# A change to a kernel

A Trainium2 kernel in Tile. Each change is traced through the code before it is run; then its result is given, and at the end why.

## The inputs

From the reference program:

~~~python
kernel_name = 'mk_adj_preln_d2_adj_512_3f3451'
def setup_inputs(seed: int = 0):
    np.random.seed(seed)
    _w = jnp.asarray
    def _rec_inputs():
        import jax
        import jax.numpy as jnp
        _gk = jax.random.key(seed)
        x = -0.0002928 + 1 * jax.random.normal(jax.random.fold_in(_gk, 1), (32, 512, 512), jnp.float32)
        _a = jax.random.bernoulli(jax.random.fold_in(_gk, 2), 0.0078125, (512, 512))
        _af = _a.astype(jnp.float32)
        adj = _af
        return x, adj
    x, adj = _rec_inputs()
    def _L0_gnn_setup():
        import jax, jax.numpy as jnp
        import numpy as np
        B, N, D, H = (4, 2048, 512, 8)
        HD = D // H
        key = jax.random.key(seed)
        ks = jax.random.split(key, 10)
        x = jax.random.normal(ks[0], (B, N, D), dtype=jnp.float32)
        adj = (jax.random.uniform(ks[1], (N, N)) < 0.1).astype(jnp.float32)
        s = 1.0 / np.sqrt(D)
        Wq = jax.random.normal(ks[2], (D, D), dtype=jnp.float32) * s
        Wk = jax.random.normal(ks[3], (D, D), dtype=jnp.float32) * s
        Wv = jax.random.normal(ks[4], (D, D), dtype=jnp.float32) * s
        Wo = jax.random.normal(ks[5], (D, D), dtype=jnp.float32) * s
        bq = jnp.zeros((D,), jnp.float32)
        bk = jnp.zeros((D,), jnp.float32)
        bv = jnp.zeros((D,), jnp.float32)
        bo = jnp.zeros((D,), jnp.float32)
        return {'x': x, 'adj': adj, 'Wq': Wq, 'bq': bq, 'Wk': Wk, 'bk': bk, 'Wv': Wv, 'bv': bv, 'Wo': Wo, 'bo': bo}
    _L0_gnn_all = _L0_gnn_setup()
    _L0_gnn_in = {k: v for k, v in _L0_gnn_all.items() if k in ('Wq', 'bq', 'Wk', 'bk', 'Wv', 'bv', 'Wo', 'bo', )}
    del _L0_gnn_all
    def _L1_gnn_setup():
        import jax, jax.numpy as jnp
        import numpy as np
        ALPHA = 0.2
        key = jax.random.key(seed)
        k0, k1, k2, k3 = jax.random.split(key, 4)
        B, N, C, F = (64, 1024, 512, 512)
        x = jax.random.normal(k0, (B, N, C), dtype=jnp.float32)
        W = jax.random.normal(k1, (C, F), dtype=jnp.float32) * (1.414 / np.sqrt(C + F))
        a = jax.random.normal(k2, (2 * F, 1), dtype=jnp.float32) * (1.414 / np.sqrt(2 * F + 1))
        beta = jnp.ones((1,), dtype=jnp.float32)
        mask = (jax.random.uniform(k3, (N, N)) < 0.3).astype(jnp.float32)
        return {'x': x, 'W': W, 'a': a, 'beta': beta, 'mask': mask}
    _L1_gnn_all = _L1_gnn_setup()
    _L1_gnn_in = {k: v for k, v in _L1_gnn_all.items() if k in ('W', 'a', 'beta', )}
    del _L1_gnn_all
    return {
        "x": x,
        "adj": adj,
        "L0_gnn_Wq": _L0_gnn_in["Wq"],
        "L0_gnn_bq": _L0_gnn_in["bq"],
        "L0_gnn_Wk": _L0_gnn_in["Wk"],
        "L0_gnn_bk": _L0_gnn_in["bk"],
        "L0_gnn_Wv": _L0_gnn_in["Wv"],
        "L0_gnn_bv": _L0_gnn_in["bv"],
        "L0_gnn_Wo": _L0_gnn_in["Wo"],
        "L0_gnn_bo": _L0_gnn_in["bo"],
        "L1_gnn_W": _L1_gnn_in["W"],
        "L1_gnn_a": _L1_gnn_in["a"],
        "L1_gnn_beta": _L1_gnn_in["beta"],
    }
~~~

## The kernel

This version passes the check below.

~~~python
from contextlib import ExitStack
import concourse.bass as bass
import concourse.tile as tile
from concourse import mybir
from concourse.bass import ts
from concourse.masks import make_identity
from concourse._compat import with_exitstack
F32 = mybir.dt.float32
BF16 = mybir.dt.bfloat16
I32 = mybir.dt.int32
AF = mybir.ActivationFunctionType
ALU = mybir.AluOpType
AX = mybir.AxisListType
BY_HAND = {
    mybir.EngineType.PE, mybir.EngineType.DVE, mybir.EngineType.Pool, mybir.EngineType.Activation,
}
P = 128
HD = 64
NEG = -1e9
EPS = 1e-5
ALPHA = 0.2
BIG = 3.0e38
VS = 2.0 ** 60
RMAX = 2.0 ** 60
H = 256
A11, A12, NA22, S1, S2, S3, S4 = range(7)
def product(nc, out, lhsT, rhs, start=True, stop=True, onto=False):
    for s in range(0, out.shape[0], HD):
        nc.tensor.matmul(
            out[s : s + HD], lhsT[:, s : s + HD], rhs, start=start, stop=stop, skip_group_check=onto
        )
def bcast_rows(ap, n):
    return bass.AP(tensor=ap.tensor, offset=ap.offset, ap=[[0, P], [1, n]])
@with_exitstack
def kernel_body(
    ctx: ExitStack,
    tc: tile.TileContext,
    x: bass.AP,
    adj: bass.AP,
    Wq: bass.AP,
    bq: bass.AP,
    Wk: bass.AP,
    bk: bass.AP,
    Wv: bass.AP,
    bv: bass.AP,
    Wo: bass.AP,
    bo: bass.AP,
    W: bass.AP,
    a: bass.AP,
    beta: bass.AP,
    out: bass.AP,
):
    nc = tc.nc
    B, N, D = x.shape
    T = N // P
    C = D // P
    NP = D // P
    const = ctx.enter_context(tc.tile_pool(name="const", bufs=1))
    def ctile(shape, name, dt=F32):
        return const.tile(shape, dt, name=name, tag=name)
    wq, wk, wv, wo = (ctile([P, 7, 2, H], n) for n in ("wq", "wk", "wv", "wo"))
    w1 = ctile([P, C, D], "w1")
    mhalf = ctile([P, T], "mhalf")
    nc.gpsimd.memset(mhalf, -0.5)
    ident = ctile([P, P], "ident")
    make_identity(nc, ident)
    ones = ctile([P, P], "ones")
    nc.gpsimd.memset(ones, 1.0)
    bq_c, bk_c, bv_c = ctile([P, C], "bq_c"), ctile([P, C], "bk_c"), ctile([P, C], "bv_c")
    for dst, src in ((bq_c, bq), (bk_c, bk), (bv_c, bv)):
        nc.gpsimd.dma_start(
            dst, bass.AP(tensor=src.tensor, offset=src.offset, ap=[[1, P], [P, C]]),
            allow_slow_non_contiguous=True,
        )
    beta_b = ctile([P, 1], "beta_b")
    nc.gpsimd.dma_start(beta_b, bcast_rows(beta, 1))
    adjT = ctile([P, T, N], "adjT", BF16)
    nmT = ctile([P, T, N], "nmT", BF16)
    edge8 = ctile([P, N], "edge8")
    wa1_r, wa2_r = ctile([P, D], "wa1_r"), ctile([P, D], "wa2_r")
    c_row = ctile([P, D], "c_row")
    fin = ctile([P, T, 2], "fin")
    dmax = ctile([P, 2, T], "dmax")
    rsum = ctile([P, B, NP], "rsum")
    bad = ctile([P, T], "bad")
    flag = ctile([1, 1], "flag", I32)
    dram = ctx.enter_context(tc.tile_pool(name="dram", bufs=2, space=bass.MemoryType.DRAM))
    def as_row(dst, col, name, mix=False):
        d = dram.tile([N], F32, name=f"row_{name}", tag="row")
        if mix:
            nc.sync.dma_start(d.rearrange("(p t) -> p t", t=T), col)
        else:
            nc.sync.dma_start(d.rearrange("(t p) -> p t", p=P), col, allow_slow_non_contiguous=True)
        nc.sync.dma_start(dst, d.unsqueeze(0).to_broadcast([P, N]))
    def mixed(ap):
        return ap.rearrange("p (q t) -> p t q", t=T)
    nc.vector.memset(fin, 0.0)
    nc.vector.memset(dmax, 0.0)
    fast = ExitStack()
    work = fast.enter_context(tc.tile_pool(name="work", bufs=2))
    psum = fast.enter_context(tc.tile_pool(name="psum", bufs=1, space=bass.MemoryType.PSUM))
    def wtile(shape, name, tag, bufs, dt=F32):
        return work.tile(shape, dt, name=name, tag=tag, bufs=bufs)
    clock = {"pe": 0.0, "dve": 0.0}
    spare, ends = [], []
    def run_spare(i):
        _, ready, cost, fn = spare.pop(i)
        clock["dve"] = max(clock["dve"], ready) + cost
        fn()
    def pe(us):
        clock["pe"] += us
        till = clock["pe"] + 0.4
        while True:
            fits = [i for i, (_, t, cost, _) in enumerate(spare) if max(clock["dve"], t) + cost <= till]
            due = [i for i, (_, t, _) in enumerate(ends) if t <= till]
            if due:
                ends.pop(due[0])[2]()
            elif fits:
                run_spare(fits[0])
            else:
                return
    def dve(us):
        clock["dve"] = max(clock["dve"], clock["pe"]) + us
    def later(key, wait, cost, fn):
        spare.append((key, max(clock["dve"], clock["pe"]) + wait, cost, fn))
    def then(key, fn):
        ends.append((key, clock["dve"], fn))
    def need(key):
        while True:
            mine = [i for i, e in enumerate(ends) if e[0] == key]
            todo = [i for i, e in enumerate(spare) if e[0] == key]
            if mine:
                ends.pop(mine[0])[2]()
            elif todo:
                run_spare(todo[0])
            else:
                return
    adj_sb = []
    def load_adj():
        for t in range(T):
            r = wtile([P, N], f"adj_{t}", "at", 4)
            nc.sync.dma_start(r, adj[ts(t, P), :])
            adj_sb.append(r)
    def edges():
        e0 = wtile([P, T], "e0", "e0", 1)
        for t in range(T):
            nc.vector.tensor_reduce(e0[:, t : t + 1], adj_sb[t], axis=AX.X, op=ALU.max)
        nc.vector.tensor_scalar(e0, e0, 0.0, HD ** -0.5, op0=ALU.not_equal, op1=ALU.mult)
        as_row(edge8, e0, "e0")
    def masks():
        for k, tag in enumerate(("x", "po", "pd", "s")):
            p = psum.tile([P, N], F32, name=f"pa_{k}", tag=tag)
            for t in range(T):
                nc.tensor.transpose(p[:, ts(t, P)], adj_sb[t][:, ts(k, P)], ident)
            nc.scalar.copy(mixed(adjT[:, k, :]), p.rearrange("p (t q) -> p t q", t=T))
        def mask(k):
            m = wtile([P, N], f"m_{k}", "y", 3)
            nc.vector.tensor_scalar(m, edge8, -(HD ** 0.5), 1.0, op0=ALU.mult, op1=ALU.add)
            m_ = m.rearrange("p (t q) -> p t q", t=T)
            nc.vector.tensor_tensor(m_, mixed(adjT[:, k, :]), m_, op=ALU.max)
            nc.vector.tensor_scalar(nmT[:, k, :], m, -NEG, NEG, op0=ALU.mult, op1=ALU.add)
        def other(t):
            sq = wtile([P, N], f"sq_{t}", "y", 3)
            nc.vector.scalar_tensor_tensor(sq, adj_sb[t], -1.0, adj_sb[t], op0=ALU.add, op1=ALU.mult)
            nc.vector.tensor_reduce(
                bad[:, t : t + 1], sq, axis=AX.X, op=ALU.max, apply_absolute_value=True
            )
        for k in range(T):
            later("nm", 1.0, 1.9, lambda k=k: mask(k))
        for t in range(T):
            later("bad", 1.0, 1.4, lambda t=t: other(t))
    def load_blocks(w, ap, name, queue):
        a21 = wtile([P, 2, H], f"a21_{name}", "hn", 4)
        for dst, r, c in ((w[:, A11], 0, 0), (w[:, NA22], 1, 1), (a21, 0, 1), (w[:, A12], 1, 0)):
            queue.dma_start(dst, ap[ts(r, H), ts(c, H)].rearrange("(c p) f -> p c f", p=P))
        return a21
    def combine(eng, w, a21, scale=None):
        if scale is not None:
            for t in (w[:, A11], w[:, A12], w[:, NA22], a21):
                eng.tensor_scalar(t, t, scale, 1.0, op0=ALU.mult, op1=ALU.mult)
        eng.tensor_tensor(w[:, S1], a21, w[:, NA22], op=ALU.add)
        eng.tensor_tensor(w[:, S2], w[:, S1], w[:, A11], op=ALU.subtract)
        eng.tensor_tensor(w[:, S3], w[:, A11], a21, op=ALU.subtract)
        eng.tensor_tensor(w[:, S4], w[:, A12], w[:, S2], op=ALU.subtract)
        eng.tensor_scalar(w[:, NA22], w[:, NA22], -1.0, 1.0, op0=ALU.mult, op1=ALU.mult)
    def value_row(a21, bvr):
        nc.gpsimd.dma_start(c_row, bcast_rows(bo, D))
        p = psum.tile([P, D], F32, name="pc", tag="x")
        for c in range(C):
            for o, blocks in enumerate(((wo[:, A11], wo[:, A12]), (a21, wo[:, NA22]))):
                product(
                    nc, p[:, ts(o, H)], bvr[:, c, :], blocks[c // 2][:, c % 2, :],
                    start=c == 0 and o == 0, stop=c == C - 1 and o == 1,
                )
        nc.vector.tensor_add(c_row, c_row, p)
        combine(nc.gpsimd, wo, a21)
    def row_constants():
        wa = wtile([P, 2, C], "wa", "wa", 1)
        def dot(g, c, ar):
            scr = wtile([P, D], f"scr_{g}_{c}", "y", 3)
            nc.vector.tensor_tensor_reduce(
                scr, w1[:, c, :], ar, 1.0, 0.0,
                op0=ALU.mult, op1=ALU.add, accum_out=wa[:, g, c : c + 1],
            )
            if c == C - 1:
                as_row((wa1_r, wa2_r)[g], wa[:, g, :], f"wa{g}")
        for g in range(2):
            ar = wtile([P, D], f"a_{g}", "s1", 1)
            nc.gpsimd.dma_start(ar, bass.AP(tensor=a.tensor, offset=a.offset + g * D, ap=[[0, P], [1, D]]))
            for c in range(C):
                later("wa", 4.0, 0.75, lambda g=g, c=c, ar=ar: dot(g, c, ar))
    def stats(src, name, mv):
        st = wtile([P, 6], f"st_{name}", "st", 4)
        nc.vector.bn_stats(st, src)
        nc.vector.bn_aggr(mv, st)
    def root(rstd, mv):
        nc.vector.tensor_scalar_add(rstd, mv[:, :, 1], EPS)
        nc.gpsimd.tensor_tensor(rstd, rstd, mhalf[:, : rstd.shape[1]], op=ALU.pow)
    def load(b):
        xs = []
        for t in range(T):
            r = wtile([P, D], f"x_{b}_{t}", "x", 4)
            nc.sync.dma_start(r, x[b, ts(t, P), :])
            xs.append(r)
        return xs
    def norm0(b, xs, wait=30.0, more=10.0):
        mv = wtile([P, T, 2], f"mv0_{b}", "mv0", 2)
        rstd = wtile([P, T], f"rs0_{b}", "rs0", 2)
        def first(t):
            stats(xs[t], f"a{b}_{t}", mv[:, t, :])
            if t == T - 1:
                root(rstd, mv)
                for u in range(T):
                    later(("x", b), more, 0.55, lambda u=u: second(u))
        def second(t):
            nc.vector.tensor_scalar(
                xs[t], xs[t], mv[:, t, 0:1], rstd[:, t : t + 1], op0=ALU.subtract, op1=ALU.mult
            )
        for t in range(T):
            later(("x", b), wait, 0.95, lambda t=t: first(t))
    def pair(b, name, p, tag, bufs):
        return wtile([P, 2, N], f"{name}_{b}_{p}", tag, bufs)
    def block(pairs, k):
        i, j = divmod(k, 2)
        return pairs[i][:, :, ts(j, H)]
    def combos(b, name, pairs):
        b11, b12, b21, b22 = (block(pairs, k) for k in range(4))
        t2, t3 = (wtile([P, 2, H], f"{name}{i}_{b}", "T", 5) for i in (2, 3))
        nc.gpsimd.tensor_tensor(t3, b22, b12, op=ALU.subtract)
        nc.gpsimd.tensor_tensor(b12, b12, b11, op=ALU.subtract)
        nc.gpsimd.tensor_tensor(t2, b22, b12, op=ALU.subtract)
        return {"b11": b11, "b21": b21, "b22": b22, "t1": b12, "t2": t2, "t3": t3}
    def fourth(b, name, B):
        B["t4"] = wtile([P, 2, H], f"{name}4_{b}", "T", 5)
        nc.gpsimd.tensor_tensor(B["t4"], B["t2"], B["b21"], op=ALU.subtract)
    def turn(b, st):
        xs = st["x"]
        need(("x", b))
        h = [pair(b, "hT", i, "hP", 2) for i in range(2)]
        def turned(p, c):
            for t in range(T):
                nc.tensor.transpose(p[:, ts(t, P)], xs[t][:, ts(c, P)], ident)
        for c, tag in ((2, "po"), (3, "x")):
            p = psum.tile([P, N], F32, name=f"pn{c}_{b}", tag=tag)
            turned(p, c)
            nc.scalar.activation(h[1][:, c - 2, :], p, AF.Relu)
        p = psum.tile([P, 2, N], F32, name=f"pn0_{b}", tag="s")
        for c in range(2):
            turned(p[:, c, :], c)
        nc.scalar.activation(h[0], p, AF.Relu)
        pe(2.4)
        st["hT"] = combos(b, "tT", h)
    def seven(name, w, B, tokens, one, two, scale=1.0, more=None):
        def times(p, a, bl, start, onto=False):
            for m in range(2):
                for c in range(2):
                    wb, hb = w[:, a, c, :], B[bl][:, c, :]
                    lhsT, rhs = (hb, wb) if tokens else (wb, hb)
                    product(
                        nc, p[:, ts(m, H)], lhsT[:, ts(m, P)], rhs,
                        start=start and m == 0 and c == 0, stop=m == 1 and c == 1, onto=onto,
                    )
            pe(1.73)
        def tile1(tag):
            return psum.tile([P, N], F32, name=f"{tag}_{name}", tag=tag)
        x_ = tile1("x")
        times(x_, A11, "b11", True)
        y_ = tile1("y")
        nc.scalar.copy(y_, x_)
        yield
        qz = psum.tile([P, 2, N], F32, name=f"qz_{name}", tag="qz")
        z_ = qz[:, 1, :]
        times(qz[:, 0, :], S1, "t1", True)
        q_ = wtile([P, N], f"q5_{name}", "q5", 1)
        nc.scalar.activation(q_, qz[:, 0, :], AF.Copy, scale=scale)
        if more:
            more(q_)
        yield
        times(y_, S2, "t2", False, onto=True)
        nc.scalar.copy(z_, y_)
        yield
        times(x_, A12, "b21", False, onto=True)
        one(0, 0, x_)
        yield
        times(z_, S3, "t3", False, onto=True)
        two(1, 1, z_, q_)
        yield
        times(y_, S4, "b22", False, onto=True)
        two(0, 1, y_, q_)
        yield
        times(z_, NA22, "t4", False, onto=True)
        one(1, 0, z_)
    def halves(p):
        return p[:, 0:H], p[:, H:]
    def proj_q(b, st):
        q = st["qT"] = [wtile([P, N], f"qT_{b}_{f}", "qT", 4) for f in range(C)]
        def one(i, k, p):
            for m, ph in enumerate(halves(p)):
                f = 2 * i + m
                nc.vector.scalar_tensor_tensor(
                    q[f][:, ts(k, H)], ph, bq_c[:, f : f + 1], edge8[:, ts(k, H)],
                    op0=ALU.add, op1=ALU.mult,
                )
                dve(0.4)
        def two(i, k, p, r):
            for m, (ph, rh) in enumerate(zip(halves(p), halves(r))):
                f = 2 * i + m
                qh = q[f][:, ts(k, H)]
                nc.vector.scalar_tensor_tensor(
                    qh, ph, bq_c[:, f : f + 1], rh, op0=ALU.add, op1=ALU.add
                )
                dve(0.4)
                nc.gpsimd.tensor_tensor(qh, qh, edge8[:, ts(k, H)], op=ALU.mult)
        return seven(f"q{b}", wq, st["hT"], False, one, two)
    def proj_k(b, st):
        kT = st["kT"] = [wtile([P, N], f"kT_{b}_{f}", "kT", 4) for f in range(C)]
        def one(i, k, p):
            for m, ph in enumerate(halves(p)):
                f = 2 * i + m
                nc.scalar.activation(
                    kT[f][:, ts(k, H)], ph, AF.Identity, bias=bk_c[:, f : f + 1]
                )
        def two(i, k, p, r):
            for m, (ph, rh) in enumerate(zip(halves(p), halves(r))):
                f = 2 * i + m
                nc.vector.scalar_tensor_tensor(
                    kT[f][:, ts(k, H)], ph, bk_c[:, f : f + 1], rh, op0=ALU.add, op1=ALU.add
                )
                dve(0.4)
        return seven(f"k{b}", wk, st["hT"], False, one, two)
    def quarter(p):
        return p.rearrange("p (t f) -> p t f", t=2)
    def proj_v(b, st):
        v = st["v"] = [pair(b, "v", i, "vP", 2) for i in range(2)]
        def one(i, k, p):
            nc.scalar.copy(v[k][:, :, ts(i, H)], quarter(p))
        def two(i, k, p, r):
            nc.vector.tensor_tensor(v[k][:, :, ts(i, H)], quarter(p), quarter(r), op=ALU.add)
            dve(0.75)
        return seven(f"v{b}", wv, st["hT"], True, one, two)
    def scores(b, j, k, st, tag):
        if tag == "xy":
            ps = [psum.tile([P, N], F32, name=f"ps{s}_{b}_{j}_{k}", tag=tag[s]) for s in range(2)]
        else:
            p = psum.tile([P, 2, N], F32, name=f"ps_{b}_{j}_{k}", tag=tag)
            ps = [p[:, s, :] for s in range(2)]
        for s in range(2):
            rows = slice(s * HD, (s + 1) * HD)
            nc.tensor.matmul(
                ps[s], st["kT"][j][rows, ts(k, P)], st["qT"][j][rows, :], start=True, stop=True
            )
        pe(0.87)
        e = wtile([P, 2, N], f"e_{b}_{j}_{k}", "e", 4)
        if tag == "xy":
            for s in range(2):
                nc.vector.tensor_tensor(e[:, s, :], ps[s], nmT[:, k, :], op=ALU.add)
            dve(1.38)
        else:
            nc.vector.tensor_tensor(
                e, p, nmT[:, k, :].unsqueeze(1).to_broadcast([P, 2, N]), op=ALU.add
            )
            dve(1.2)
        st["e"][j].append(e)
        def rest():
            nc.scalar.activation(e, e, AF.Exp)
            if k == 1:
                st["es"][j] = wtile([P, 2, N], f"es_{b}_{j}", "es", 1)
            if k:
                one, es = (st["e"][j][0] if k == 1 else st["es"][j]), st["es"][j]
                for s in range(2):
                    nc.gpsimd.tensor_tensor(es[:, s, :], one[:, s, :], e[:, s, :], op=ALU.add)
        if k < T - 1:
            rest()
        else:
            then("e", rest)
    def values(b, j, st):
        need("rd")
        need("e")
        po = st["po"] = psum.tile([P, N], F32, name=f"po_{b}_{j}", tag="po")
        e, v = st["e"][j], st["v"]
        for k in range(T):
            for s in range(2):
                nc.tensor.matmul(
                    po[s * HD : (s + 1) * HD, :],
                    v[k // 2][:, k % 2, (2 * j + s) * HD : (2 * j + s + 1) * HD],
                    e[k][:, s, :], start=k == 0, stop=k == T - 1,
                )
        pd = st["pd"] = psum.tile([P, N], F32, name=f"pd_{b}_{j}", tag="pd")
        for s in range(2):
            nc.tensor.matmul(
                pd[s * HD : (s + 1) * HD, :], ones[:, :HD], st["es"][j][:, s, :], start=True, stop=True
            )
        pe(4.5)
        if j % 2 == 0:
            st["o"].append(pair(b, "oT", j // 2, "oP", 3))
        nc.scalar.copy(st["o"][j // 2][:, j % 2, :], po)
    def finish(b, j, st):
        def divide():
            o = st["o"][j // 2][:, j % 2, :]
            rd = wtile([P, N], f"rd_{b}_{j}", "rd", 1)
            nc.vector.reciprocal(rd, st["pd"])
            def rest():
                junk = wtile([P, N], f"rj_{b}_{j}", "rj", 1, BF16)
                nc.scalar.activation(junk, rd, AF.Copy, accum_out=rsum[:, b, j : j + 1])
                nc.gpsimd.tensor_tensor(o, o, rd, op=ALU.mult)
            then("rd", rest)
        later("rd", 0.0, 3.4, divide)
    def residual(b, st, i, tag="x1", bufs=3):
        r = pair(b, "x1", i, tag, bufs)
        nc.sync.dma_start(r, x[b, ts(i, H), :].rearrange("(t p) f -> p t f", p=P))
        for t in range(2):
            nc.gpsimd.tensor_tensor(r[:, t, :], r[:, t, :], c_row, op=ALU.add)
        st["x1"].append(r)
    def out_proj(b, st):
        x1 = st["x1"]
        st["mv"] = wtile([P, T, 2], f"mv1_{b}", "mv1", 2)
        st["s12"] = wtile([P, 2, T], f"s12_{b}", "s12", 2)
        st["hn"] = [None] * T
        def add(i, k, p):
            r = x1[k][:, :, ts(i, H)]
            nc.vector.scalar_tensor_tensor(r, quarter(p), 1.0 / VS, r, op0=ALU.mult, op1=ALU.add)
            dve(0.75)
        def one(i, k, p):
            add(i, k, p)
            if i == 1:
                norm1(b, st, (0, 1))
        def two(i, k, p, r):
            add(i, k, p)
            if i == 0:
                norm1(b, st, (2, 3))
        def more(q_):
            for i in (1, 0):
                r = x1[1][:, :, ts(i, H)]
                nc.gpsimd.tensor_tensor(r, r, quarter(q_), op=ALU.add)
        return seven(f"w{b}", wo, st["oT"], True, one, two, 1.0 / VS, more)
    def norm1(b, st, rows):
        key = ("hn", b)
        mv = st["mv"][:, rows[0] : rows[-1] + 1, :]
        rstd = wtile([P, 2], f"rs1_{b}_{rows[0]}", "rs1", 2)
        def first(i):
            t = rows[i]
            stats(st["x1"][t // 2][:, t % 2, :], f"b{b}_{t}", mv[:, i, :])
            if i:
                root(rstd, mv)
                later(key, 2.5, 0.4, second)
        def second():
            nb = wtile([P, 2], f"nb_{b}_{rows[0]}", "nb", 2)
            nc.vector.scalar_tensor_tensor(nb, mv[:, :, 0], -1.0, rstd, op0=ALU.mult, op1=ALU.mult)
            def rest():
                for i, t in enumerate(rows):
                    hn = wtile([P, D], f"hn_{b}_{t}", "hn", 4)
                    nc.scalar.activation(
                        hn, st["x1"][t // 2][:, t % 2, :], AF.Relu,
                        bias=nb[:, i : i + 1], scale=rstd[:, i : i + 1],
                    )
                    st["hn"][t] = hn
                    for g, r in ((0, wa1_r), (1, wa2_r)):
                        later(key, 1.2 + i, 0.8, lambda t=t, g=g, r=r: third(t, g, r))
            then(key, rest)
        def third(t, g, r):
            scr = wtile([P, D], f"scr_{b}_{t}_{g}", "y", 3)
            nc.vector.tensor_tensor_reduce(
                scr, st["hn"][t], r, 1.0, 0.0, op0=ALU.mult, op1=ALU.add,
                accum_out=st["s12"][:, g, t : t + 1],
            )
            st["dots"] += 1
            if st["dots"] == 2 * T:
                logits(b, st)
        for i in range(2):
            later(key, 0.0, 0.95, lambda i=i: first(i))
    def logits(b, st):
        s12 = st["s12"]
        row = wtile([P, N], f"s1_{b}", "s1", 1)
        as_row(row, s12[:, 0, :], f"s1_{b}", mix=True)
        def rest(k):
            z = wtile([P, N], f"at_{b}_{k}", "at", 4)
            nc.vector.scalar_tensor_tensor(
                z, row, s12[:, 1, k : k + 1], adjT[:, k, :], op0=ALU.add, op1=ALU.mult
            )
            nc.vector.scalar_tensor_tensor(z, z, ALPHA, z, op0=ALU.mult, op1=ALU.max)
            st["at"].append(z)
            def summed():
                nc.scalar.activation(z, z, AF.Exp)
                if k == 1:
                    st["as"] = wtile([P, N], f"as_{b}", "as", 1)
                    nc.gpsimd.tensor_tensor(st["as"], st["at"][0], z, op=ALU.add)
                elif k > 1:
                    nc.gpsimd.tensor_tensor(st["as"], st["as"], z, op=ALU.add)
            then(("at", b), summed)
        for k in range(T):
            later(("at", b), 4.5, 1.6, lambda k=k: rest(k))
    def diagonal(b, st):
        need(("hn", b))
        need(("at", b))
        pd = psum.tile([P, T, HD], F32, name=f"pe_{b}", tag="x")
        for t in range(T):
            product(nc, pd[:, t, :], mixed(st["as"])[:, t, :], ones[:, :HD], start=True, stop=True)
        pe(0.25)
        bd = wtile([P, T], f"bd_{b}", "bd", 2)
        nc.vector.tensor_scalar(bd, pd[:, :, 0], beta_b, 1.0, op0=ALU.mult, op1=ALU.mult)
        rd = wtile([P, T], f"rd1_{b}", "rd1", 2)
        nc.vector.reciprocal(rd, pd[:, :, 0])
        st["rd1"] = rd
        for k in range(T):
            d = mixed(st["at"][k])[:, k, :]
            nc.vector.scalar_tensor_tensor(d, ident, bd[:, k : k + 1], d, op0=ALU.mult, op1=ALU.add)
        dve(2.0)
        nc.vector.scalar_tensor_tensor(fin, st["mv"], 0.0, fin, op0=ALU.mult, op1=ALU.add)
        nc.vector.tensor_tensor(dmax[:, 0, :], dmax[:, 0, :], pd[:, :, 0], op=ALU.max)
        nc.vector.tensor_tensor(dmax[:, 1, :], dmax[:, 1, :], rd, op=ALU.max)
    def gather(b, c, st):
        p = psum.tile([P, N], F32, name=f"pg_{b}_{c}", tag="xy"[c % 2])
        for k in range(T):
            product(
                nc, p, st["hn"][k][:, ts(c, P)], st["at"][k], start=k == 0, stop=k == T - 1
            )
        pe(3.43)
        if c % 2 == 0:
            st["g"].append(pair(b, "gT", c // 2, "hP", 2))
        g = st["g"][c // 2][:, c % 2, :]
        nc.scalar.copy(g.rearrange("p (t q) -> p t q", t=T), mixed(p))
        st["gT"].append(g)
    def final(b, t, st):
        p = psum.tile([P, D], F32, name=f"py_{b}_{t}", tag="xy"[t % 2])
        for c in range(C):
            product(
                nc, p, st["gT"][c][:, ts(t, P)], w1[:, c, :], start=c == 0, stop=c == C - 1
            )
        pe(3.43)
        r = st["rd1"][:, t : t + 1]
        y = wtile([P, D], f"y_{b}_{t}", "y", 3)
        nc.scalar.activation(y, p, AF.Exp, scale=r)
        nc.vector.tensor_scalar(y, y, 1.0, -1.0, op0=ALU.min, op1=ALU.add)
        nc.vector.scalar_tensor_tensor(y, p, r, y, op0=ALU.mult, op1=ALU.max)
        dve(1.9)
        nc.gpsimd.tensor_tensor(y, y, st["x1"][t // 2][:, t % 2, :], op=ALU.add)
        nc.sync.dma_start(out[b, ts(t, P), :], y)
    states = {}
    def new_state(b):
        states[b] = {
            "x": load(b), "e": [[] for _ in range(NP)], "es": {}, "o": [], "x1": [], "at": [], "g": [], "gT": [],
            "dots": 0,
        }
        norm0(b, states[b]["x"], *((36.0, 6.0) if b > 1 else (6.0, 2.0)))
    def unit(b, j):
        s = states.get(b)
        done = (b, j - 1) if j else (b - 1, NP - 1)
        if done[0] in states:
            values(*done, states[done[0]])
        if s is not None and j < NP:
            for k, tag in enumerate(("s", "xy", "qz", "s")):
                scores(b, j, k, s, tag)
        if done[0] in states:
            finish(*done, states[done[0]])
    def step(b):
        cur, nxt = states.get(b), states.get(b + 1)
        prev, old = states.get(b - 1), states.get(b - 2)
        def run(pieces):
            for _ in pieces:
                pass
        def V():
            run(proj_v(b, cur))
        def G():
            for c in range(C):
                gather(b - 2, c, old)
        def Y():
            for t in range(T):
                final(b - 2, t, old)
        def turned():
            turn(b + 1, nxt)
            if b + 2 < B:
                new_state(b + 2)
        def W():
            fourth(b - 1, "uT", prev["oT"])
            run(out_proj(b - 1, prev))
        def K():
            fourth(b + 1, "tT", nxt["hT"])
            run(proj_k(b + 1, nxt))
        def U():
            need("rd")
            prev["oT"] = combos(b - 1, "uT", prev["o"])
        parts = {
            "V": V, "D": lambda: diagonal(b - 2, old), "G": G, "Y": Y, "N": turned, "W": W,
            "K": K, "U": U, "r": lambda: residual(b - 1, prev, 0, *(("e", 4) if b == B else ())),
            "R": lambda: residual(b - 1, prev, 1, *(("e", 4) if b == B else ())),
            "Q": lambda: run(proj_q(b + 1, nxt)),
            "c": lambda: value_row(ao, bvr), "w": row_constants,
        }
        order = {
            0: "0V1N2c3wKQ", 1: "0VU1r2NRW3KQ", B - 1: "0VDU1G2rYRW3", B: "0DUGrRWY", B + 1: "DGY",
        }.get(b, "0VDU1G2rYNRW3KQ")
        for part in order:
            if part.isdigit():
                unit(b, int(part))
            else:
                parts[part]()
        if b == 0:
            need("nm")
            need("bad")
        if b == B + 1:
            judge()
        states.pop(b - 2, None)
    def judge():
        ok = wtile([P, T, 6], "ok", "ok", 1)
        nc.vector.tensor_scalar(ok[:, :, 0:2], fin, 0.0, 1.0, op0=ALU.is_equal, op1=ALU.mult)
        nc.vector.tensor_scalar(
            ok[:, :, 2:4], dmax.rearrange("p g t -> p t g"), RMAX, 1.0, op0=ALU.is_le, op1=ALU.mult
        )
        nc.vector.tensor_scalar(ok[:, :, 4], bad, 0.0, 1.0, op0=ALU.is_equal, op1=ALU.mult)
        rm = wtile([P, NP], "rm", "rm", 1)
        nc.vector.tensor_reduce(rm, rsum.rearrange("p b j -> p j b"), axis=AX.X, op=ALU.max)
        nc.vector.tensor_scalar(ok[:, :, 5], rm, RMAX, 1.0, op0=ALU.is_le, op1=ALU.mult)
        okm = wtile([P, 1], "okm", "okm", 1)
        nc.vector.tensor_reduce(okm, ok, axis=AX.XY, op=ALU.min)
        p = psum.tile([1, 1], F32, name="pok", tag="s")
        nc.tensor.matmul(p, okm, ones[:, 0:1], start=True, stop=True)
        nc.vector.tensor_scalar(flag, p, P - 0.5, 1.0, op0=ALU.is_lt, op1=ALU.mult)
    with tc.manual_schedule(engines=BY_HAND):
        nc.scalar.activation(bad, mhalf, AF.Exp)
        new_state(0)
        ak = load_blocks(wk, Wk, "k", nc.scalar)
        load_adj()
        aq = load_blocks(wq, Wq, "q", nc.sync)
        y_ = psum.tile([P, N], F32, name="y_first", tag="y")
        qz = psum.tile([P, 2, N], F32, name="qz_first", tag="qz")
        for _ in range(6):
            for p in (y_, qz[:, 0, :], qz[:, 1, :]):
                for t in range(T):
                    product(nc, p[:, ts(t, P)], ones, ident, start=t == 0, stop=t == T - 1)
        need(("x", 0))
        combine(nc.vector, wk, ak)
        turn(0, states[0])
        fourth(0, "tT", states[0]["hT"])
        edges()
        combine(nc.gpsimd, wq, aq)
        for _ in proj_k(0, states[0]):
            pass
        av = load_blocks(wv, Wv, "v", nc.sync)
        new_state(1)
        ao = load_blocks(wo, Wo, "o", nc.sync)
        nc.sync.dma_start(w1, W.rearrange("(c p) f -> p c f", p=P))
        masks()
        combine(nc.gpsimd, wv, av, VS)
        for _ in proj_q(0, states[0]):
            pass
        bvr = wtile([P, C, P], "bvr", "as", 1)
        nc.vector.tensor_copy(bvr, bv_c.unsqueeze(2).to_broadcast([P, C, P]))
        need("nm")
        for b in range(B + 2):
            step(b)
    fast.close()
    again = nc.values_load(flag[0:1, 0:1], min_val=0, max_val=1,
                           skip_runtime_bounds_check_because="a comparison")
    with tc.If(again > 0):
        general_path(
            tc, x, adj, out, beta_b, ident, mhalf,
            ((wq, Wq), (wk, Wk), (wv, Wv), (wo, Wo)), w1, (bq_c, bk_c), (bv, bo, a),
        )
def general_path(tc, x, adj, out, beta_b, ident, mhalf, weights, w1, cols, rows):
    nc = tc.nc
    B, N, D = x.shape
    T = N // P
    C = D // P
    plain = []
    for w, ap in weights:
        w = w.rearrange("p a c f -> p (a c f)")[:, : C * D].rearrange("p (c f) -> p c f", c=C)
        nc.sync.dma_start(w, ap.rearrange("(c p) f -> p c f", p=P))
        plain.append(w)
    wq, wk, wv, wo = plain
    bq_c, bk_c = cols
    with ExitStack() as ctx:
        work = ctx.enter_context(tc.tile_pool(name="gwork", bufs=1))
        psum = ctx.enter_context(tc.tile_pool(name="gpsum", bufs=1, space=bass.MemoryType.PSUM))
        def wt(shape, name):
            return work.tile(shape, F32, name="g_" + name, tag="g_" + name)
        def pt(shape, name):
            return psum.tile(shape, F32, name="g_" + name, tag="g_p" + name[:2])
        bv_b, bo_b = wt([P, D], "bv"), wt([P, D], "bo")
        nc.sync.dma_start(bv_b, bcast_rows(rows[0], D))
        nc.sync.dma_start(bo_b, bcast_rows(rows[1], D))
        adj_sb, nmask = wt([P, T, N], "adj"), wt([P, T, N], "nmask")
        nc.sync.dma_start(adj_sb, adj.rearrange("(t p) k -> p t k", p=P))
        nc.vector.tensor_scalar(nmask, adj_sb, -1.0, 1.0, op0=ALU.mult, op1=ALU.add)
        nc.vector.tensor_scalar_mul(nmask, nmask, NEG)
        wa, wa2 = wt([P, 2, C], "wa"), wt([P, C, P], "wa2")
        scr = wt([P, D], "scr")
        for g in range(2):
            ar = wt([P, D], f"ar{g}")
            nc.sync.dma_start(ar, bass.AP(tensor=rows[2].tensor, offset=rows[2].offset + g * D, ap=[[0, P], [1, D]]))
            for c in range(C):
                nc.vector.tensor_tensor_reduce(
                    scr, w1[:, c, :], ar, 1.0, 0.0,
                    op0=ALU.mult, op1=ALU.add, accum_out=wa[:, g, c : c + 1],
                )
        for c in range(C):
            nc.vector.tensor_copy(wa2[:, c, :], wa[:, 1, c : c + 1].to_broadcast([P, P]))
        xt, xn, hT = wt([P, T, D], "x"), wt([P, T, D], "xn"), wt([P, C, N], "hT")
        qT, kT, v = wt([P, C, N], "qT"), wt([P, C, N], "kT"), wt([P, T, D], "v")
        pr, prT, oT = wt([P, T, N], "pr"), wt([P, T, N], "prT"), wt([P, C, N], "oT")
        mv, rstd, st = wt([P, T, 2], "mv"), wt([P, T], "rstd"), wt([P, 6], "st")
        mx, den, s1 = wt([P, T], "mx"), wt([P, T], "den"), wt([P, T], "s1")
        def norm_relu_T():
            for t in range(T):
                nc.vector.bn_stats(st, xt[:, t, :])
                nc.vector.bn_aggr(mv[:, t, :], st)
            nc.vector.tensor_scalar_add(rstd, mv[:, :, 1], EPS)
            nc.gpsimd.tensor_tensor(rstd, rstd, mhalf, op=ALU.pow)
            for t in range(T):
                nc.vector.tensor_scalar(
                    xn[:, t, :], xt[:, t, :], mv[:, t, 0:1], rstd[:, t : t + 1],
                    op0=ALU.subtract, op1=ALU.mult,
                )
            turned(xn, hT, AF.Relu)
        def turned(src, dst, func):
            for k in range(T):
                p = pt([P, N], "tr")
                for t in range(T):
                    nc.tensor.transpose(p[:, ts(t, P)], src[:, t, ts(k, P)], ident)
                nc.scalar.activation(dst[:, k, :], p, func)
        def tok(lhs, w, t):
            p = pt([P, D], "mm")
            for c in range(C):
                nc.tensor.matmul(p, lhs[:, c, ts(t, P)], w[:, c, :], start=c == 0, stop=c == C - 1)
            return p
        with tc.For_i(0, B, 1) as b:
            xb = x[bass.ds(b, 1)].rearrange("o (t p) d -> p (o t) d", p=P)
            nc.sync.dma_start(xt, xb)
            norm_relu_T()
            for f in range(C):
                for w, bias, dst in ((wq, bq_c, qT), (wk, bk_c, kT)):
                    p = pt([P, N], "mm")
                    for c in range(C):
                        nc.tensor.matmul(p, w[:, c, ts(f, P)], hT[:, c, :], start=c == 0, stop=c == C - 1)
                    scale = HD ** -0.5 if dst is qT else 1.0
                    nc.vector.tensor_scalar(
                        dst[:, f, :], p, bias[:, f : f + 1], scale, op0=ALU.add, op1=ALU.mult
                    )
            for t in range(T):
                p = tok(hT, wv, t)
                nc.vector.tensor_add(v[:, t, :], p, bv_b)
            for h in range(D // HD):
                j, s = divmod(h, 2)
                head = slice(s * HD, (s + 1) * HD)
                for t in range(T):
                    p = pt([P, N], "sc")
                    nc.tensor.matmul(p, qT[head, j, ts(t, P)], kT[head, j, :], start=True, stop=True)
                    nc.vector.tensor_tensor_reduce(
                        pr[:, t, :], p, nmask[:, t, :], -1.0, BIG,
                        op0=ALU.add, op1=ALU.min, accum_out=mx[:, t : t + 1],
                    )
                    nc.scalar.activation(
                        pr[:, t, :], pr[:, t, :], AF.Exp, bias=mx[:, t : t + 1], scale=-1.0,
                        accum_out=den[:, t : t + 1],
                    )
                    nc.vector.reciprocal(den[:, t : t + 1], den[:, t : t + 1])
                    nc.vector.tensor_scalar(
                        pr[:, t, :], pr[:, t, :], den[:, t : t + 1], 1.0, op0=ALU.mult, op1=ALU.mult
                    )
                turned(pr, prT, AF.Copy)
                p = pt([P, N], "o")
                for k in range(T):
                    nc.tensor.matmul(
                        p[head, :], v[:, k, ts(h, HD)], prT[:, k, :], start=k == 0, stop=k == T - 1
                    )
                nc.scalar.copy(oT[head, j, :], p[head, :])
            for t in range(T):
                p = tok(oT, wo, t)
                nc.vector.tensor_add(xt[:, t, :], xt[:, t, :], bo_b)
                nc.vector.tensor_add(xt[:, t, :], p, xt[:, t, :])
            norm_relu_T()
            ps2 = pt([P, N], "s2")
            for c in range(C):
                nc.tensor.matmul(ps2, wa2[:, c, :], hT[:, c, :], start=c == 0, stop=c == C - 1)
            for t in range(T):
                p = pt([P, 1], "sc")
                for c in range(C):
                    nc.tensor.matmul(p, hT[:, c, ts(t, P)], wa[:, 0, c : c + 1], start=c == 0, stop=c == C - 1)
                nc.vector.tensor_copy(s1[:, t : t + 1], p)
            for t in range(T):
                e = pr[:, t, :]
                nc.scalar.activation(e, ps2, AF.Identity, bias=s1[:, t : t + 1])
                nc.vector.scalar_tensor_tensor(e, e, ALPHA, e, op0=ALU.mult, op1=ALU.max)
                nc.vector.tensor_tensor_reduce(
                    e, e, adj_sb[:, t, :], 1.0, -BIG,
                    op0=ALU.mult, op1=ALU.max, accum_out=mx[:, t : t + 1],
                )
                nc.vector.tensor_scalar_mul(mx[:, t : t + 1], mx[:, t : t + 1], -1.0)
                nc.scalar.activation(
                    e, e, AF.Exp, bias=mx[:, t : t + 1], accum_out=den[:, t : t + 1]
                )
                nc.vector.reciprocal(den[:, t : t + 1], den[:, t : t + 1])
                p = tok(hT, w1, t)
                nc.scalar.copy(v[:, t, :], p)
            turned(pr, prT, AF.Copy)
            for t in range(T):
                p = pt([P, D], "o")
                for k in range(T):
                    nc.tensor.matmul(p, prT[:, k, ts(t, P)], v[:, k, :], start=k == 0, stop=k == T - 1)
                nc.vector.tensor_scalar(
                    xn[:, t, :], v[:, t, :], beta_b, 1.0, op0=ALU.mult, op1=ALU.mult
                )
                y = xn[:, t, :]
                nc.vector.scalar_tensor_tensor(
                    y, p, den[:, t : t + 1], y, op0=ALU.mult, op1=ALU.add
                )
                nc.vector.tensor_scalar_min(scr, y, 0.0)
                nc.scalar.activation(scr, scr, AF.Exp)
                nc.vector.scalar_tensor_tensor(y, y, 0.0, xt[:, t, :], op0=ALU.max, op1=ALU.add)
                nc.vector.scalar_tensor_tensor(y, scr, -1.0, y, op0=ALU.add, op1=ALU.add)
            nc.sync.dma_start(out[bass.ds(b, 1)].rearrange("o (t p) d -> p (o t) d", p=P), xn)
_INS = [
    "x", "adj", "L0_gnn_Wq", "L0_gnn_bq", "L0_gnn_Wk", "L0_gnn_bk", "L0_gnn_Wv", "L0_gnn_bv",
    "L0_gnn_Wo", "L0_gnn_bo", "L1_gnn_W", "L1_gnn_a", "L1_gnn_beta",
]
_OUTS = [((32, 512, 512), "float32")]
def kernel(**inputs):
    import numpy as _np
    import concourse.bacc as _bacc
    import concourse.tile as _tile
    from concourse import mybir as _mybir
    from concourse.bass_utils import run_bass_kernel_spmd as _run
    nc = _bacc.Bacc("TRN2", target_bir_lowering=False, num_devices=1)
    arrays, args = {}, []
    for name in _INS:
        a = _np.ascontiguousarray(inputs[name])
        arrays[f"in_{name}_dram"] = a
        args.append(nc.dram_tensor(f"in_{name}_dram", a.shape, _mybir.dt.from_np(a.dtype), kind="ExternalInput").ap())
    for i, (shape, dtype) in enumerate(_OUTS):
        dt = _mybir.dt.from_np(_np.dtype(dtype))
        args.append(nc.dram_tensor(f"out_{i}_dram", shape, dt, kind="ExternalOutput").ap())
    with _tile.TileContext(nc) as tc:
        kernel_body(tc, *args)
    r = _run(nc, [arrays], core_ids=[0])
    got = tuple(r.results[0][f"out_{i}_dram"] for i in range(len(_OUTS)))
    return got[0]
~~~

## The check

Each version is built for the chip and then run in the instruction-level simulator with its race detector on. The run must end, and the outputs must be finite and agree with the reference within bounds. A version can fail by a data race, a semaphore race, a deadlock, NaN or inf, wrong values, a read of memory that it has not written, or a refusal by the build. The simulator fills memory that was never written with NaN and refuses most reads of bytes that still belong to an earlier tile. Tile gives a tile its slot at its first write; tiles of one tag take their slots in the order in which the code first writes them, while other ready work may be reordered; a deadlock over slots is found when the kernel is built.

## Change 1, to the kernel above

~~~diff
--- before.py
+++ after.py
@@ -24,6 +24,7 @@
 RMAX = 2.0 ** 60
 H = 256
 A11, A12, NA22, S1, S2, S3, S4 = range(7)
+GAP = (12.0, 14.0, 28.0, 24.0)
 def product(nc, out, lhsT, rhs, start=True, stop=True, onto=False):
     for s in range(0, out.shape[0], HD):
         nc.tensor.matmul(
@@ -104,25 +105,29 @@
     clock = {"pe": 0.0, "dve": 0.0}
     spare, ends = [], []
     def run_spare(i):
-        _, ready, cost, fn = spare.pop(i)
+        _, ready, cost, fn, _ = spare.pop(i)
         clock["dve"] = max(clock["dve"], ready) + cost
         fn()
     def pe(us):
         clock["pe"] += us
         till = clock["pe"] + 0.4
         while True:
-            fits = [i for i, (_, t, cost, _) in enumerate(spare) if max(clock["dve"], t) + cost <= till]
             due = [i for i, (_, t, _) in enumerate(ends) if t <= till]
+            fits = [
+                (by, i) for i, (_, t, cost, _, by) in enumerate(spare)
+                if max(clock["dve"], t) + cost <= till
+            ]
             if due:
                 ends.pop(due[0])[2]()
             elif fits:
-                run_spare(fits[0])
+                run_spare(min(fits)[1])
             else:
                 return
     def dve(us):
         clock["dve"] = max(clock["dve"], clock["pe"]) + us
-    def later(key, wait, cost, fn):
-        spare.append((key, max(clock["dve"], clock["pe"]) + wait, cost, fn))
+    def later(key, wait, by, cost, fn):
+        now = max(clock["dve"], clock["pe"])
+        spare.append((key, now + wait, cost, fn, now + by))
     def then(key, fn):
         ends.append((key, clock["dve"], fn))
     def need(key):
@@ -166,9 +171,9 @@
                 bad[:, t : t + 1], sq, axis=AX.X, op=ALU.max, apply_absolute_value=True
             )
         for k in range(T):
-            later("nm", 1.0, 1.9, lambda k=k: mask(k))
+            later("nm", 1.0, 5.0, 1.9, lambda k=k: mask(k))
         for t in range(T):
-            later("bad", 1.0, 1.4, lambda t=t: other(t))
+            later("bad", 1.0, 60.0, 1.4, lambda t=t: other(t))
     def load_blocks(w, ap, name, queue):
         a21 = wtile([P, 2, H], f"a21_{name}", "hn", 4)
         for dst, r, c in ((w[:, A11], 0, 0), (w[:, NA22], 1, 1), (a21, 0, 1), (w[:, A12], 1, 0)):
@@ -208,7 +213,7 @@
             ar = wtile([P, D], f"a_{g}", "s1", 1)
             nc.gpsimd.dma_start(ar, bass.AP(tensor=a.tensor, offset=a.offset + g * D, ap=[[0, P], [1, D]]))
             for c in range(C):
-                later("wa", 4.0, 0.75, lambda g=g, c=c, ar=ar: dot(g, c, ar))
+                later("wa", 4.0, 40.0, 0.75, lambda g=g, c=c, ar=ar: dot(g, c, ar))
     def stats(src, name, mv):
         st = wtile([P, 6], f"st_{name}", "st", 4)
         nc.vector.bn_stats(st, src)
@@ -231,13 +236,13 @@
             if t == T - 1:
                 root(rstd, mv)
                 for u in range(T):
-                    later(("x", b), more, 0.55, lambda u=u: second(u))
+                    later(("x", b), more, more + 5.0, 0.55, lambda u=u: second(u))
         def second(t):
             nc.vector.tensor_scalar(
                 xs[t], xs[t], mv[:, t, 0:1], rstd[:, t : t + 1], op0=ALU.subtract, op1=ALU.mult
             )
         for t in range(T):
-            later(("x", b), wait, 0.95, lambda t=t: first(t))
+            later(("x", b), wait, wait + 20.0, 0.95, lambda t=t: first(t))
     def pair(b, name, p, tag, bufs):
         return wtile([P, 2, N], f"{name}_{b}_{p}", tag, bufs)
     def block(pairs, k):
@@ -260,8 +265,8 @@
         def turned(p, c):
             for t in range(T):
                 nc.tensor.transpose(p[:, ts(t, P)], xs[t][:, ts(c, P)], ident)
-        for c, tag in ((2, "po"), (3, "x")):
-            p = psum.tile([P, N], F32, name=f"pn{c}_{b}", tag=tag)
+        for c, tag in ((2, "po"), (3, "qz")):
+            p = psum.tile([P, 1 if c == 2 else 2, N], F32, name=f"pn{c}_{b}", tag=tag)[:, 0, :]
             turned(p, c)
             nc.scalar.activation(h[1][:, c - 2, :], p, AF.Relu)
         p = psum.tile([P, 2, N], F32, name=f"pn0_{b}", tag="s")
@@ -381,14 +386,15 @@
             )
             dve(1.2)
         st["e"][j].append(e)
+        def total(k, e):
+            if k == 1:
+                st["es"][j] = wtile([P, 2, N], f"es_{b}_{j}", "es", 1)
+            one, es = (st["e"][j][0] if k == 1 else st["es"][j]), st["es"][j]
+            nc.vector.tensor_tensor(es, one, e, op=ALU.add)
         def rest():
             nc.scalar.activation(e, e, AF.Exp)
-            if k == 1:
-                st["es"][j] = wtile([P, 2, N], f"es_{b}_{j}", "es", 1)
             if k:
-                one, es = (st["e"][j][0] if k == 1 else st["es"][j]), st["es"][j]
-                for s in range(2):
-                    nc.gpsimd.tensor_tensor(es[:, s, :], one[:, s, :], e[:, s, :], op=ALU.add)
+                later("es", 2.2 if k < T - 1 else 1.2, GAP[j] - 6.0 + k, 1.2, lambda: total(k, e))
         if k < T - 1:
             rest()
         else:
@@ -396,6 +402,7 @@
     def values(b, j, st):
         need("rd")
         need("e")
+        need("es")
         po = st["po"] = psum.tile([P, N], F32, name=f"po_{b}_{j}", tag="po")
         e, v = st["e"][j], st["v"]
         for k in range(T):
@@ -415,16 +422,18 @@
             st["o"].append(pair(b, "oT", j // 2, "oP", 3))
         nc.scalar.copy(st["o"][j // 2][:, j % 2, :], po)
     def finish(b, j, st):
-        def divide():
-            o = st["o"][j // 2][:, j % 2, :]
-            rd = wtile([P, N], f"rd_{b}_{j}", "rd", 1)
-            nc.vector.reciprocal(rd, st["pd"])
-            def rest():
-                junk = wtile([P, N], f"rj_{b}_{j}", "rj", 1, BF16)
-                nc.scalar.activation(junk, rd, AF.Copy, accum_out=rsum[:, b, j : j + 1])
-                nc.gpsimd.tensor_tensor(o, o, rd, op=ALU.mult)
-            then("rd", rest)
-        later("rd", 0.0, 3.4, divide)
+        o = st["o"][j // 2][:, j % 2, :]
+        rd = wtile([P, N], f"rd_{b}_{j}", "rd", 1)
+        def divide(k):
+            nc.vector.reciprocal(rd[:, ts(k, H)], st["pd"][:, ts(k, H)])
+            if k:
+                then("rd", rest)
+        def rest():
+            junk = wtile([P, N], f"rj_{b}_{j}", "rj", 1, BF16)
+            nc.scalar.activation(junk, rd, AF.Copy, accum_out=rsum[:, b, j : j + 1])
+            nc.gpsimd.tensor_tensor(o, o, rd, op=ALU.mult)
+        for k in range(2):
+            later("rd", 0.0, GAP[(j + 1) % NP] - 4.0, 1.7, lambda k=k: divide(k))
     def residual(b, st, i, tag="x1", bufs=3):
         r = pair(b, "x1", i, tag, bufs)
         nc.sync.dma_start(r, x[b, ts(i, H), :].rearrange("(t p) f -> p t f", p=P))
@@ -462,7 +471,7 @@
             stats(st["x1"][t // 2][:, t % 2, :], f"b{b}_{t}", mv[:, i, :])
             if i:
                 root(rstd, mv)
-                later(key, 2.5, 0.4, second)
+                later(key, 2.5, 6.0, 0.4, second)
         def second():
             nb = wtile([P, 2], f"nb_{b}_{rows[0]}", "nb", 2)
             nc.vector.scalar_tensor_tensor(nb, mv[:, :, 0], -1.0, rstd, op0=ALU.mult, op1=ALU.mult)
@@ -475,7 +484,7 @@
                     )
                     st["hn"][t] = hn
                     for g, r in ((0, wa1_r), (1, wa2_r)):
-                        later(key, 1.2 + i, 0.8, lambda t=t, g=g, r=r: third(t, g, r))
+                        later(key, 1.2 + i, 10.0, 0.8, lambda t=t, g=g, r=r: third(t, g, r))
             then(key, rest)
         def third(t, g, r):
             scr = wtile([P, D], f"scr_{b}_{t}_{g}", "y", 3)
@@ -487,28 +496,29 @@
             if st["dots"] == 2 * T:
                 logits(b, st)
         for i in range(2):
-            later(key, 0.0, 0.95, lambda i=i: first(i))
+            later(key, 0.0, 6.0, 0.95, lambda i=i: first(i))
     def logits(b, st):
         s12 = st["s12"]
         row = wtile([P, N], f"s1_{b}", "s1", 1)
         as_row(row, s12[:, 0, :], f"s1_{b}", mix=True)
-        def rest(k):
+        def start(k):
             z = wtile([P, N], f"at_{b}_{k}", "at", 4)
             nc.vector.scalar_tensor_tensor(
                 z, row, s12[:, 1, k : k + 1], adjT[:, k, :], op0=ALU.add, op1=ALU.mult
             )
             nc.vector.scalar_tensor_tensor(z, z, ALPHA, z, op0=ALU.mult, op1=ALU.max)
             st["at"].append(z)
-            def summed():
+            def rest():
                 nc.scalar.activation(z, z, AF.Exp)
+                if k:
+                    later(("at", b), 1.0, 8.0, 0.75, total)
+            def total():
                 if k == 1:
                     st["as"] = wtile([P, N], f"as_{b}", "as", 1)
-                    nc.gpsimd.tensor_tensor(st["as"], st["at"][0], z, op=ALU.add)
-                elif k > 1:
-                    nc.gpsimd.tensor_tensor(st["as"], st["as"], z, op=ALU.add)
-            then(("at", b), summed)
+                nc.vector.tensor_tensor(st["as"], st["at"][0] if k == 1 else st["as"], z, op=ALU.add)
+            then(("at", b), rest)
         for k in range(T):
-            later(("at", b), 4.5, 1.6, lambda k=k: rest(k))
+            later(("at", b), 4.5, 20.0, 1.5, lambda k=k: start(k))
     def diagonal(b, st):
         need(("hn", b))
         need(("at", b))
@@ -561,7 +571,7 @@
             "x": load(b), "e": [[] for _ in range(NP)], "es": {}, "o": [], "x1": [], "at": [], "g": [], "gT": [],
             "dots": 0,
         }
-        norm0(b, states[b]["x"], *((36.0, 6.0) if b > 1 else (6.0, 2.0)))
+        norm0(b, states[b]["x"], *((70.0, 4.0) if b > 1 else (6.0, 2.0)))
     def unit(b, j):
         s = states.get(b)
         done = (b, j - 1) if j else (b - 1, NP - 1)
~~~

### Trace

1. Hunks in order.
 - `GAP`: new constants.
 - `run_spare`/`pe`/`later`: entries gain a deadline `by`, and the fitting entry with the smallest `by` runs, not the first listed.
 - `masks`, `row_constants`, `norm0`, `norm1`: deadlines only; "bad" gets 60, "wa" gets 40.
 - `turn`: c=3 moves from PSUM tag "x" to "qz", and c=2's tile becomes [P,1,N] in "po".
 - `scores`: the "es" sums move from Pool to DVE as spare work of 1.2 each.
 - `values`: `need("es")`.
 - `finish`: reciprocal in two halves, `rd` taken at once.
 - `logits`: sums move to DVE as spare work.
 - `new_state`: wait 70.

2. Are "es" sums ordered 1, 2, 3? `by` and ready time both grow with k: k=3 is queued at least 1.2 after k=2 and waits 1.2 against 2.2. `need` takes list order. `need("es")` follows `need("e")`, so the k=3 entry exists before the flush. The single "es" slot is read by `pd` before the next j writes it. Closed.

3. Do the halves of `rd` run in order? Both have equal ready time and `by`, so index decides and k=0 goes first; `rest` is queued by k=1. `need("rd")` in `values` empties this before `st["pd"]` is replaced. Closed.

4. Does the "qz" move disturb the accumulation onto z_? `seven` copies into `qz[:, 1, :]` by ScalarE and then accumulates. The Trainium skill's page on PSUM says only TensorE changes has_written and clearing is per 2 KiB bank. The transposes touch bank `[:, 0, :]` alone; the z_ bank keeps the bits set by `qz_first` or the scores. Closed. [P,1,N] in "po" is still one bank.

5. Are "at" sums complete before `diagonal`? `need(("at", b))` loops over ends and spare until neither holds the key, and totals carry that key. Closed.

6. Which single-slot tags depend on when spare work runs? `row_constants`: `ar = wtile([P, D], f"a_{g}", "s1", 1)` with `nc.gpsimd.dma_start(ar, ...)` for g=0 and g=1 at once, while the readers `dot(g, c, ar)` are deferred. One slot: the a_1 DMA needs a_0 released, hence dots (0,0..3) on DVE. Pool is in `BY_HAND`, so everything Pool issues afterwards stands behind that DMA. Question: does some DVE instruction placed before those dots need later Pool work?

7. Step 0's order is `"0V1N2c3wKQ"`. After w, K begins with `fourth(b + 1, "tT", nxt["hT"])`, a Pool subtract making t4. K's last piece, `times(z_, NA22, "t4", ...)`, reads it on PE. PE is by hand too, so all of Q's matmuls follow. Q's first DVE instruction is `one(0, 0, x_)`, after its fourth `times`. So the four dots of g=0 must be issued within K or Q's first four `pe(1.73)` calls. The clocks decide.

8. Run the clocks. Setup: `need(("x",0))` gives dve 14.0; `turn` pe 2.4; `proj_k` ends pe 14.51, dve 15.6. x1 firsts: ready 21.6, by 41.6. nm: ready 16.6, by 20.6. bad: ready 16.6, by 75.6. In `proj_q`: one bad at 18.0, nm to 19.9 and 21.8, two x1 firsts, six other 0.4 pieces and `one` again, dve 27.44 at pe 26.62; `need("nm")` makes dve 31.24. Three bads remain.

9. Unit 0: pe 30.10, dve 36.22. V: es1 and one x1 first in either order (a near tie at 37.42 that converges at 38.37), then the last x1 first, es2; ends pe 42.21, dve 42.43. Unit 1: es3 forced to 43.63; at pe 46.71 four x1 seconds reach 45.83; at pe 47.58 a bad runs to 47.23. Scores end pe 50.19, dve 52.56. Two bads remain. N: pe 52.59; x2 is ready only at 122.59.

10. Unit 2: `need("rd")` 3.4 to 55.96 and `need("es")` 3.6 to 59.56; pe 57.09; scores end pe 60.57, dve 64.54. Unit 3: rd to 67.94, es to 71.54; scores end pe 68.55, dve 76.52. The modelled DVE is now 8 ahead; the forced es work is new on it.

11. At w: wa ready 80.52, by 116.52. Also waiting: two bads (by 75.6), es1 (by 93.12), es2 (95.32), e3's exp, two rd halves (96.52).
 K: till 77.60 fires e3's exp, es3 by 98.20; `two` makes 78.00. Till 79.33: es1 to 79.20; `two` makes 80.00. Till 81.06: wa would end 81.27, nothing fits.
 Q call 1, till 82.79: bad to 81.4, then es2 to 82.6 (wa 82.15 fits but has a later `by`). Call 2, till 84.52: bad to 84.0. Call 3, till 86.25: rd half to 85.7. Call 4, till 87.98: rd half to 87.4; wa would end 88.15, no.
 Then `one(0, 0, x_)` is issued on DVE. No dot has been issued at all.

12. The cycle: DVE `one(0,0)` waits for Q's x_ matmuls; they stand behind K's NA22 matmul on PE, which waits for t4; t4 stands on Pool behind the a_1 DMA; that DMA waits for the "s1" slot, held by a_0 until dots (0,0..3); those stand on DVE behind `one(0,0)`. Pool is in `BY_HAND`, so Pool cannot pass it.

13. Could the old order have met the same cycle? Without es on DVE, units 2 and 3 force only 3.4 each, the lead at w is about 3, and wa is ready near 7 after pe; about 19 of PE time covers rd, `two` and four dots. So the cycle is new: deadline sorting puts wa last, and es work takes the gaps.

14. Remaining places: "as" (bvr, then as_0) is read in c at step 0, long before; "at" against `adj_sb` is guarded by `need("bad")` ending step 0. Operands of the new DVE adds are fp32 SBUF, legal.

15. Weighing: the slot cycle over "s1" in step 0 is fixed at trace time and independent of run timing; the margin is four dots missing, not one. No other fault was found. The forecast is a deadlock, found when the kernel is built.

Verdict before the run: it deadlocks (chance of passing: 6 in 100).

### Result

The version deadlocked.

~~~text
DeadlockException: Deadlock detected!
Tile x1_1_1_2130 (needed by I-2131, InstDMACopy from kernel.py::439) is waiting for a slot of tag 'x1' of pool 'work' (bufs=3); all of that tag's slots are held by x1_0_0_1259, x1_0_1_1369, x1_1_0_2012.
Tile x_3_0_1359 (needed by I-1360, InstDMACopy from kernel.py::228) is waiting for a slot of tag 'x' of pool 'work' (bufs=4); all of that tag's slots are held by x_2_0_765, x_2_1_767, x_2_2_769, x_2_3_771.
Tile a_1_900 (needed by I-901, InstDMACopy from kernel.py::214) is waiting for a slot of tag 's1' of pool 'work' (bufs=1); all of that tag's slots are held by a_0_898.
If the tiles on a line above must be live at the same time, raise bufs= for their tag or give some of them another tag.
  line 861, in kernel: with _tile.TileContext(nc) as tc:
~~~

## Trying a fix

Steps 6 and 12 found it: `a_1_900` at kernel.py::214 waits on Pool for the only "s1" slot, held by `a_0_898`, whose dots come too late on DVE. One cure is to issue the a_1 DMA after those four dots. The x1 and x lines are likely followers.

~~~diff
--- before.py
+++ after.py
@@ -210,9 +210,12 @@
             if c == C - 1:
                 as_row((wa1_r, wa2_r)[g], wa[:, g, :], f"wa{g}")
-        for g in range(2):
+                if g == 0:
+                    fetch(1)
+        def fetch(g):
             ar = wtile([P, D], f"a_{g}", "s1", 1)
             nc.gpsimd.dma_start(ar, bass.AP(tensor=a.tensor, offset=a.offset + g * D, ap=[[0, P], [1, D]]))
             for c in range(C):
                 later("wa", 4.0, 40.0, 0.75, lambda g=g, c=c, ar=ar: dot(g, c, ar))
+        fetch(0)
     def stats(src, name, mv):
         st = wtile([P, 6], f"st_{name}", "st", 4)
@@ -628,4 +631,5 @@
             need("nm")
             need("bad")
+            need("wa")
         if b == B + 1:
             judge()
~~~

Pool reaches the a_1 DMA only after all readers of a_0 are issued, so t4 no longer stands behind it. `need("wa")` ends step 0 with all eight dots issued, so `third` cannot read `wa1_r` or `wa2_r` unwritten and `s1_0` cannot wait for missing readers. No tile is added. The later clocks shift, but the other single-slot tags are guarded by `need` or by issue order. A fault hidden by the deadlock is the remaining risk. Chance of passing: 88 in 100.

The patched version passed the check.

The pass confirms that issuing a_1's DMA after the four dots of a_0 removes the cycle; the patched version was not run on a chip. The patch cures the fault. a_1's load is no later for it, since with one "s1" slot that load could not start before the dots of a_0 anyway; what comes later is the queueing of the four dots of g=1. `need("wa")` forces any leftover dots by the end of step 0. No run tested that line alone, so its need is not proven. Draining "wa" just before K is another place to mend, which no run tried.

## Why change 1 failed

The rule comes from the code: `BY_HAND` includes Pool, so a DMA that waits for a slot on Pool holds up all that Pool issues later, and the readers that free the slot must not depend on any of it. In the first kernel `fits[0]` went by list order and the "es" sums were on Pool, so the dots likely came before `one(0, 0, x_)`; no printed order shows it.

On a chip. The build stops while the instructions are being ordered, so no program exists and nothing reaches a chip.

The trace in hindsight. Steps 6, 7, 11 and 12 decide the case and hold: step 7 found the link, step 11 recounted that no dot precedes `one(0, 0, x_)`, and step 12 closed the cycle.

Step 13 rests on an estimate of the old order ("the lead at w is about 3"); the first kernel's pass agrees with it, but its clocks were not printed. The result leaves the doubts closed in steps 2 to 5 unjudged for the failing version, since its build stopped; the patched version, which keeps those lines, passed.

To carry over. When a change reorders deferred work, find each tile that must wait for a slot of its tag and whose first write sits on a queue kept in written order. Check that the readers freeing the slot neither depend on later work of that queue nor stand, on their own queue, behind an instruction that does.
